# A change to a kernel

A Trainium2 kernel in raw Bass. Each change is traced through the code before it is run; then its result is given, and at the end why.

## The inputs

The reference program's inputs, by name, type and shape:

~~~text
x: float32 [8, 128, 512]
itok_B_2_6: int32 [8]
itok_Bx16_0_63: int32 [8, 16]
itok_B_207_1644: int32 [8]
condB_codebook: float32 [8]
itok_B_3_7: int32 [8]
L0_cond_W_gate: float32 [1376, 512]
L0_cond_W_up: float32 [1376, 512]
L0_cond_W_down: float32 [512, 1376]
L0_cond_A_gate: float32 [1, 16, 16, 512]
L0_cond_B_gate: float32 [1, 16, 1376, 16]
L0_cond_A_up: float32 [1, 16, 16, 512]
L0_cond_B_up: float32 [1, 16, 1376, 16]
L0_cond_A_down: float32 [1, 16, 16, 1376]
L0_cond_B_down: float32 [1, 16, 512, 16]
L1_cond_Wq: float32 [4096, 512]
L1_cond_Wk: float32 [1024, 512]
L1_cond_Wv: float32 [1024, 512]
L1_cond_Wo: float32 [512, 4096]
L1_cond_q_norm_w: float32 [128]
L1_cond_k_norm_w: float32 [128]
L1_cond_k_cache: float32 [64, 32, 8, 128]
L1_cond_v_cache: float32 [64, 32, 8, 128]
L2_cond_weight: float32 [512, 512]
L2_cond_scale_log: float32 [512, 4, 1]
L2_cond_lora_A: float32 [64, 512]
L2_cond_lora_B: float32 [512, 64]
L3_cond_weight: float32 [8, 512, 512]
~~~

## The kernel

This version passes the check below. Parts that the changes do not touch are left out, as marked.

~~~python
from contextlib import ExitStack
import numpy as np
import concourse.bass as bass
from concourse import mybir
F32 = mybir.dt.float32
F32R = mybir.dt.float32r
BF16 = mybir.dt.bfloat16
I32 = mybir.dt.int32
ALU = mybir.AluOpType
ACT = mybir.ActivationFunctionType
AX_X = mybir.AxisListType.X
P = 128
B, T, HID = 8, 128, 512
# ... lines 14 to 21 left out
D, HQ, HK = 128, 32, 8
REP = HQ // HK
NPP, PSIZE = 16, 32
L = NPP * PSIZE
LC = L // P
KEYS = L + T
KC = KEYS // P
SPLIT = KEYS // 2
QW = REP * D
QKV = QW + 2 * D
UNITS = HK * B
# ... lines 33 to 45 left out
class Unit:
    def __init__(self, turn, k):
        self.turn, self.k = turn, k
    def __add__(self, n):
        return Unit(self.turn, self.k + n)
    def exists(self):
        return self.turn is not None or 0 <= self.k < UNITS
    @property
    def seq(self):
        return self.k % B
    @property
    def head(self):
        return self.k // B if self.turn is None else self.turn + self.k // B
    def count(self, per, n):
        return self.k * per + n if self.turn is None else self.turn * (B * per) + (self.k * per + n)
    def heads(self, per, n):
        return (self.k // B) * per + n if self.turn is None else self.turn * per + ((self.k // B) * per + n)
def run_steps(engine, step):
    for k in (-1, 0, 1):
        step(Unit(None, k))
    with engine.Fori(0, HK - 1) as turn:
        for k in range(2, 2 + B):
            step(Unit(turn, k))
    for k in range(UNITS - B + 2, UNITS + 2):
        step(Unit(None, k))
# ... lines 71 to 76 stand in the diff
    ctx = ExitStack()
    with ctx:
        def dram(name, shape):
            return nc.dram_tensor(name, shape, F32, kind="Internal").ap()
        def sem(name):
            return ctx.enter_context(nc.semaphore(name))
        def keep(name, shape, dt=F32):
            return ctx.enter_context(nc.sbuf_tensor(name, shape, dt))
        k_pages = dram("k_pages", (B, L, HK, D))
        v_pages = dram("v_pages", (B, L, HK, D))
# ... lines 87 to 89 left out
        ring0 = ctx.enter_context(nc.psum_tensor("ring0", [P, 512], F32))
        ring1 = ctx.enter_context(nc.psum_tensor("ring1", [P, 512], F32))
        o_ps = ctx.enter_context(nc.psum_tensor("o_ps", [P, 512], F32))
        proj_ps = ctx.enter_context(nc.psum_tensor("proj_ps", [P, 512], F32))
        score_ps = [sc0, sc1]
        ring = [ring0, ring1]
# ... lines 96 to 101 left out
        ident = keep("ident", [P, P])
        half_neg = keep("half_neg", [P, 8])
        idx = keep("idx", [1, B * NPP + 2 * B], I32)
        l0 = ExitStack()
        def l0_sb(name, shape, dt=F32):
            return l0.enter_context(nc.sbuf_tensor(name, shape, dt))
# ... lines 108 to 129 left out
        nw = l0_sb("nw", [P, 3, D])
        l0.close()
        l1 = ExitStack()
        def l1_sb(name, shape, dt=F32):
            return l1.enter_context(nc.sbuf_tensor(name, shape, dt))
        xh = l1_sb("xh", [P, B, C, T], F32R)
        xl = l1_sb("xl", [P, B, C, T], F32R)
# ... lines 137 to 144 stand in the diff
        k_sb = l1_sb("k_sb", [P, D])
        sq_q = l1_sb("sq_q", [P, QW])
        sq_k = l1_sb("sq_k", [P, D])
        q_cos = l1_sb("q_cos", [P, QW])
        q_sin = l1_sb("q_sin", [P, QW])
        k_cos = l1_sb("k_cos", [P, D])
        k_sin = l1_sb("k_sin", [P, D])
        qTh = l1_sb("qTh", [P, 2, QW], F32R)
# ... lines 153 to 161 stand in the diff
        rstd = l1_sb("rstd", [P, 2, 8])
        top = l1_sb("top", [P, 8])
        bias = l1_sb("bias", [P, 8])
        total = l1_sb("total", [P, 8])
        inv = l1_sb("inv", [P, 8])
        l1.close()
        l2 = ExitStack()
        def l2_sb(name, shape, dt=F32):
            return l2.enter_context(nc.sbuf_tensor(name, shape, dt))
# ... lines 171 to 173 left out
        x3T = l2_sb("x3T", [P, 2, C, T])
        l2.close()
        names = """idx_in x_in xT_in xT_in2 lbg_in2 lbu_in2 lag_in lau_in lad_in lbg_in lbu_in lbd_in wd_in l2_in code_in nw_in len_in
# ... lines 177 to 192 stand in the diff
        @block.sync
        def _(sp):
            def load(dst, src, s):
                sp.dma_start(dst, src).then_inc(s, 16)
# ... lines 197 to 200 left out
            sp.wait_ge(S["idx_in"], 48)
            def adapter(b):
                return sp.value_load(idx[0:1, B * NPP + b:B * NPP + b + 1], min_val=0, max_val=15)
# ... lines 204 to 225 left out
            for b in range(B):
                for j in range(NPP):
                    n = b * NPP + j
                    pg = sp.value_load(idx[0:1, n:n + 1], min_val=0, max_val=63)
                    for src, dst in (("k_cache", k_pages), ("v_cache", v_pages)):
                        load(dst[b, j * PSIZE:(j + 1) * PSIZE, :, :].rearrange("s h d -> s (h d)"),
                             ins[src][bass.ds(pg, 1), :, :, :].rearrange("a s h d -> (a s) (h d)"), page_in[b])
            def of_head(pages, u):
                v = pages[u.seq, :, :, :].rearrange("(c p) h d -> p c (h d)", p=P)
                return v[:, :, bass.ds(u.head * D, D)]
# ... lines 236 to 247 stand in the diff
                             ).then_inc(stage_in[c % 2], 16)
            def load_wo(u, h):
                sp.dma_start(stage[:, h % 2, 0:HID],
                             ins["WoT"][bass.ds(u.head, 1), :, h, :].rearrange("a p n -> (a p) n")
                             ).then_inc(stage_in[h % 2], 16)
            def step(u):
                if u.k == -1:
                    first = u + 1
                    sp.wait_ge(S["down"], B)
# ... lines 257 to 264 stand in the diff
                    for h in range(REP):
                        sp.wait_ge(S["wqkv_l" if h < 2 else "wo_l"], h + 3 if h < 2 else h - 1)
                        load_wo(first, h)
# ... lines 268 to 273 stand in the diff
                        load_wqkv(u + 3, c)
                if u.seq == 6 and (u + 2).exists():
                    for c in range(2, C):
                        sp.wait_ge(S["wqkv_l"], (u + 2).heads(C, c - 1))
                        load_wqkv(u + 2, c)
                    for h in range(2):
                        sp.wait_ge(S["wqkv_l"], (u + 2).heads(C, h + 3))
                        load_wo(u + 2, h)
                if u.seq == 1 and u.k > 1 and u.exists():
                    for h in range(2, REP):
                        sp.wait_ge(S["wo_l"], u.heads(REP, h - 1))
                        load_wo(u, h)
            run_steps(sp, step)
            sp.wait_ge(S["kv_done"], UNITS)
            load(w2[:, :, :], w2_dram, S["w2_loaded"])
            for b in range(B):
                if b >= 2:
                    sp.wait_ge(S["l3_done"], b - 1)
                a = sp.value_load(idx[0:1, B * NPP + B + b:B * NPP + B + b + 1], min_val=0, max_val=7)
                load(w3[:, b % 2, :, :], ins["W3T"][bass.ds(a, 1), :, :, :].rearrange("a p c n -> (a p) c n"), w3_load[b % 2])
            for b in range(B):
                sp.wait_ge(S["x4_added"], b + 1)
                load(out[b, :, :], x_sb[:, b, :], S["stored"])
            sp.wait_ge(S["stored"], 16 * B)
        @block.gpsimd
        def _(pool):
            pool.memset(ident[:, :], 0.0).then_inc(S["ident_set"], 1)
# ... lines 301 to 311 left out
            pool.memset(half_neg[:, :], -0.5).then_inc(S["const_set"], 1)
            pool.iota(pos_i[:, :], pattern=[[0, B]], base=0, channel_multiplier=1).then_inc(S["iota_set"], 1)
            pool.iota(key_i[:, :], pattern=[[1, L]], base=0, channel_multiplier=0).then_inc(S["iota_set"], 1)
# ... lines 315 to 318 left out
            pool.dma_start(nw[:, 2, 0:D // 2], ins["inv_freq"].partition_broadcast(P)).then_inc(S["nw_in"], 16)
# ... lines 320 to 333 left out
            for j in range(HALF):
                r = slice(j * RANK, (j + 1) * RANK)
                n = B * NPP + HALF + j
# ... lines 337 to 351 stand in the diff
                    pool.tensor_tensor(
# ... lines 353 to 364 stand in the diff
                for s in range(2):
                    pool.tensor_tensor(k_sin[:, s * 64:(s + 1) * 64], k_sb[:, (1 - s) * 64:(2 - s) * 64],
                                       rope_tab[:, 3, b, s * 64:(s + 1) * 64], ALU.mult).then_inc(S["ksin"], 1)
                pool.wait_ge(S["k_var"], n.count(1, 1))
                if n.turn is not None or n.k >= 2:
# ... lines 370 to 375 stand in the diff
        def _(act_e):
            act_e.wait_ge(S["ang_ready"], 2)
            for n in range(2):
                act_e.activation(prep[:, 4 + n, :], prep[:, 2 + n, :], ACT.Sin).then_inc(S["sin_ready"], 1)
            def group_scale(g):
# ... lines 381 to 383 left out
                act_e.activation(prep[:, 2, :], ring[1][:, :], ACT.Copy).then_inc(S["delta_copied"], 1)
                act_e.wait_ge(S["w2_in"], 32 * (g + 1))
                act_e.activation(prep[:, 1, :], prep[:, 1, :], ACT.Exp).then_inc(S["scale_exp"], 1)
            for hf in range(2):
                for m in range(FC):
# ... lines 389 to 392 left out
                    act_e.activation(e_sb[0:rows(m), n % 2, :], gate_ps[n % 2][0:rows(m), :], ACT.Exp,
                                     scale=-1.0).then_inc(S["exp_g"], 1)
                    if hf == 0 and m % 2 == 0 and m < 2 * C:
                        group_scale(m // 2)
            for b in range(B):
                act_e.wait_ge(S["x1T"], b + 1)
                act_e.activation(xh[:, b, :, :], ring[b % 2][:, :].rearrange("p (c t) -> p c t", c=C),
                                 ACT.Copy).then_inc(S["x1h"], 1)
            def split_wqkv(u, c):
                if c < 2 and (u.turn is not None or u.k >= B):
                    act_e.wait_ge(S["kv_done"], (u).count(1, 0))
                act_e.wait_ge(stage_in[c % 2], staged(u, "in", c))
                act_e.activation(wh[:, c, :], stage[:, c % 2, :], ACT.Copy).then_inc(S["wqkv_h"], 1)
            def split_wo(u, h):
                if h < 1 and (u.turn is not None or u.k >= B):
                    act_e.wait_ge(S["y"], u.count(1, -1))
                act_e.wait_ge(stage_in[h % 2], staged(u, "out", h))
# ... lines 410 to 449 stand in the diff
                    if after:
# ... lines 451 to 468 stand in the diff
                        act_e.wait_ge(S["kcos"], u.count(1, 1))
                        act_e.wait_ge(S["ksin"], u.count(2, 2))
# ... lines 471 to 491 stand in the diff
                    act_e.wait_ge(S["knT"], n.count(1, 1))
                    act_e.activation(kTh[:, n.k % 2, L:KEYS], ring[1][:, 0:T], ACT.Copy).then_inc(S["knh"], 1)
                if u.seq == 6 and (u + 2).exists():
                    for c in (0, 1):
                        split_wqkv(u + 2, c)
            run_steps(act_e, step)
            for b in range(B):
# ... lines 499 to 501 left out
                act_e.activation(x2T[:, b % 2, :, :], ring[0][:, :].rearrange("p (c t) -> p c t", c=C),
                                 ACT.Copy).then_inc(S["x2T_copied"], 1)
# ... lines 504 to 506 left out
                act_e.activation(x3T[:, b % 2, :, :], ring[1][:, :].rearrange("p (c t) -> p c t", c=C),
                                 ACT.Copy).then_inc(S["x3T_copied"], 1)
        @block.tensor
        def _(pe):
            mm = nc.tensor.matmul
            pe.wait_ge(S["ident_set"], 2)
            pe.wait_ge(S["l2_in"], 32)
            def delta(g):
                if g:
                    pe.wait_ge(S["delta_copied"], g)
                mm(ring[1][:, :], l2a[:, g * P:(g + 1) * P], l2b[:, :], start=True, stop=True).then_inc(S["delta"], 1)
            for hf in range(2):
# ... lines 519 to 557 left out
                for j in range(HALF):
# ... lines 559 to 566 left out
                    mm(down_ps[b % 2], tb[:, 2, ts], lbd[:, hf, :], start=False, stop=True).then_inc(S["down"], 1)
# ... lines 568 to 589 left out
            def scores(u, h):
                hs = slice(h * D, (h + 1) * D)
                par = u.k % 2
                if h == 0:
                    for name in ("qh", "ql", "kch", "kcl", "knh", "knl"):
                        pe.wait_ge(S[name], u.count(1, 1))
                if h >= 2:
                    pe.wait_ge(S["topped"], u.count(REP, h - 1))
                elif u.turn is not None or u.k >= 1:
                    pe.wait_ge(S["topped"], u.count(REP, h - 1))
                for s in range(2):
                    ks = slice(s * SPLIT, (s + 1) * SPLIT)
                    for k, (a, w) in enumerate(((qTh, kTh), (qTh, kTl), (qTl, kTh))):
                        i = mm(score_ps[h % 2][:, s, 0:SPLIT], a[:, par, hs], w[:, par, ks], start=k == 0, stop=k == 2)
# ... lines 604 to 628 stand in the diff
                pe.wait_ge(S["oh"], pp.count(1, 1))
# ... lines 630 to 636 stand in the diff
                    pe.wait_ge(S["wo_h"], pp.heads(REP, REP))
                    pe.wait_ge(S["wo_l"], pp.heads(REP, REP))
                k = 0
                for h in range(REP):
                    hs = slice(h * D, (h + 1) * D)
                    for a, w in ((oTh, woh), (oTh, wol), (oTl, woh)):
                        i = mm(proj_ps[:, :], a[:, hs], w[:, h, :], start=k == 0, stop=k == 3 * REP - 1)
# ... lines 644 to 668 stand in the diff
            def step(u):
                n, p, pp = u + 1, u + -1, u + -2
                if u.exists():
                    scores(u, 0)
                if p.exists():
                    transpose_p(p, 0)
# ... lines 675 to 680 stand in the diff
                    if pp.exists():
# ... lines 682 to 712 stand in the diff
                if b >= 1:
                    pe.wait_ge(S["x4_added"], b)
                for c in range(C):
                    i = mm(down_ps[1], x3T[:, b % 2, c, :], w3[:, b % 2, c, :], start=c == 0, stop=c == C - 1)
                i.then_inc(S["l3_done"], 1)
            def turn_x(b, slot, name, waits):
                for w, v in waits:
                    pe.wait_ge(S[w], v)
# ... lines 721 to 727 stand in the diff
                pe.wait_ge(S["x2T_copied"], b + 1)
                if b >= 1:
                    pe.wait_ge(S["x3_added"], b)
                for c in range(C):
                    i = mm(down_ps[0], x2T[:, b % 2, c, :], w2[:, c, :], start=c == 0, stop=c == C - 1)
# ... lines 733 to 742 left out
        def _(dve):
# ... lines 744 to 783 left out
            for n in range(2):
                v.tensor_tensor(rope_tab[:, 2 * n, :, 0:64], cos, wide(n, 0), ALU.mult)
                v.tensor_tensor(rope_tab[:, 2 * n, :, 64:128], cos, wide(n, 1), ALU.mult).then_inc(S["rope_ready"], 1)
                v.tensor_tensor(rope_tab[:, 2 * n + 1, :, 64:128], sin, wide(n, 0), ALU.mult)
                v.scalar_tensor_tensor(rope_tab[:, 2 * n + 1, :, 0:64], sin, -1.0, wide(n, 1),
                                       ALU.mult, ALU.mult).then_inc(S["rope_ready"], 1)
# ... lines 790 to 797 left out
            def weight2(g):
                w, scale, delta, tmp, norm = (prep[:, n, :] for n in range(5))
# ... lines 800 to 817 left out
                v.tensor_tensor(w, tmp, delta, ALU.add).then_inc(S["w2_ready"], 1)
            dve.wait_ge(S["blk_set"], 3)
            for hf in range(2):
                dve.wait_ge(S["t_gate"], hf + 1)
                v.tensor_tensor(tb[:, 0, :], ring[0][0:LR, :], blk[:, :], ALU.mult).then_inc(S["tb_gate"], 1)
                dve.wait_ge(S["t_up"], hf + 1)
                v.tensor_tensor(tb[:, 1, :], ring[1][0:LR, :], blk[:, :], ALU.mult).then_inc(S["tb_up"], 1)
                for m in range(FC):
# ... lines 826 to 829 left out
                    v.tensor_scalar(e, e, 1.0, None, ALU.add).then_inc(S["inv_g"], 1)
                    dve.wait_ge(S["inv_g"], 2 * n + 1)
                    v.reciprocal(r_sb[0:r, :], e).then_inc(S["inv_g"], 1)
                    dve.wait_ge(S["inv_g"], 2 * n + 2)
                    v.tensor_tensor(e, gate_ps[n % 2][0:r, :], r_sb[0:r, :], ALU.mult).then_inc(S["gated"], 1)
# ... lines 835 to 838 left out
                    v.tensor_tensor(act[0:r, m, :], e, up_ps[n % 2][0:r, :], ALU.mult).then_inc(S["act_set"], 1)
# ... lines 840 to 842 left out
                v.tensor_tensor(tb[:, 2, :], ring[0][0:LR, :], blk[:, :], ALU.mult).then_inc(S["tb_down"], 1)
                if hf == 0:
                    dve.wait_ge(S["x_in"], 16)
                for j in range(HALF):
                    b = hf * HALF + j
                    dve.wait_ge(S["down"], b + 1)
                    v.tensor_tensor(x_sb[:, b, :], x_sb[:, b, :], down_ps[b % 2], ALU.add).then_inc(S["x1_added"], 1)
            for b in range(B):
                dve.wait_ge(S["x1h"], b + 1)
                v.tensor_tensor(xl[:, b, :, :], ring[b % 2][:, :].rearrange("p (c t) -> p c t", c=C),
                                xh[:, b, :, :].bitcast(F32), ALU.subtract).then_inc(S["x1l"], 1)
            def split_wqkv(u, c):
                dve.wait_ge(S["wqkv_h"], u.heads(C, c + 1))
                v.tensor_tensor(wl[:, c, :], stage[:, c % 2, :], wh[:, c, :].bitcast(F32), ALU.subtract
                                ).then_inc(S["wqkv_l"], 1)
            def split_wo(u, h):
                dve.wait_ge(S["wo_h"], u.heads(REP, h + 1))
                v.tensor_tensor(wol[:, h, :], stage[:, h % 2, 0:HID], woh[:, h, :].bitcast(F32), ALU.subtract
# ... lines 861 to 870 stand in the diff
                                       accum_out=top[:, h:h + 1]).then_inc(S["topped"], 1)
                dve.wait_ge(S["topped"], u.count(REP, h + 1))
                if h == 0:
                    dve.wait_ge(S["q_pow"], u.count(1, 1))
                if u.turn is not None or u.k >= 1:
# ... lines 876 to 889 stand in the diff
                    for c in range(C):
                        split_wqkv(n, c)
                    for h in range(REP):
                        split_wo(n, h)
                elif u.seq == 7 and n.exists():
                    for c in (2, 3):
                        split_wqkv(n, c)
                if pp.exists():
                    dve.wait_ge(S["oh"], pp.count(1, 1))
# ... lines 899 to 911 stand in the diff
                        dve.wait_ge(S["qT"], n.count(1, 0))
                    v.tensor_tensor(q_cos[:, :].rearrange("p (h d) -> p h d", h=REP),
# ... lines 914 to 919 stand in the diff
                    v.tensor_reduce(var[:, par, 0:REP], sq_q[:, :].rearrange("p (h d) -> p h d", h=REP), AX_X, ALU.add
                                    ).then_inc(S["q_ss"], 1)
# ... lines 922 to 938 stand in the diff
                    v.tensor_tensor(k_cos[:, :], k_sb[:, :], rope_tab[:, 2, n.seq, :], ALU.mult).then_inc(S["kcos"], 1)
                    dve.wait_ge(S["k_sq"], n.count(1, 1))
                    if n.turn is not None or n.k >= 2:
                        dve.wait_ge(S["k_pow"], n.count(1, -1))
                    v.tensor_reduce(var[:, par, REP:REP + 1], sq_k[:, :], AX_X, ALU.add).then_inc(S["k_ss"], 1)
# ... lines 944 to 972 stand in the diff
            run_steps(dve, step)
            def add3(b):
                dve.wait_ge(S["l2_done"], b + 1)
                v.tensor_tensor(x_sb[:, b, :], x_sb[:, b, :], down_ps[0], ALU.add).then_inc(S["x3_added"], 1)
            def add4(b):
                dve.wait_ge(S["l3_done"], b + 1)
                dve.wait_ge(S["x3_added"], b + 1)
                v.tensor_tensor(x_sb[:, b, :], x_sb[:, b, :], down_ps[1], ALU.add).then_inc(S["x4_added"], 1)
            dve.wait_ge(S["y_added"], UNITS)
# ... lines 982 to 986 left out
def kernel(**inputs):
# ... lines 988 to 999 left out
    wq = g["L1_cond_Wq"].T.reshape(HID, HK, QW)
    wk = g["L1_cond_Wk"].T.reshape(HID, HK, D)
    wv = g["L1_cond_Wv"].T.reshape(HID, HK, D)
    arrays = {
        "x": g["x"],
        "xT": blocks(g["x"].reshape(B * T, HID).T),
        "pages": g["itok_Bx16_0_63"],
        "ad0": g["itok_B_2_6"],
# ... lines 1008 to 1014 stand in the diff
        "AgT": lora_in(g["L0_cond_A_gate"]),
        "AuT": lora_in(g["L0_cond_A_up"]),
# ... lines 1017 to 1021 left out
        "Wqkv": blocks(_np.concatenate([wq, wk, wv], axis=2).transpose(1, 0, 2)),
        "WoT": g["L1_cond_Wo"].T.reshape(HK, REP, D, HID).transpose(0, 2, 1, 3),
# ... lines 1024 to 1041 left out
~~~

## The check

Each version is built for the chip and then run in the instruction-level simulator with its race detector on. The run must end, and the outputs must be finite and agree with the reference within bounds. A version can fail by a data race, a semaphore race, a deadlock, NaN or inf, wrong values, a read of memory that it has not written, or a refusal by the build. The simulator fills memory that was never written with NaN and refuses most reads of bytes that still belong to an earlier tile.

## Change 1, to the kernel above

~~~diff
--- before.py
+++ after.py
@@ -71,6 +71,8 @@
 def staged(u, kind, c):
     n = c // 2 + 1 + (2 if kind == "out" else 0)
     return u.heads(4 * 16, 16 * n)
+def p_slot(u, h):
+    return 2 * (u.k % 2) + h if h < 2 else 2 + h
 def rows(m):
     return P if m < FC - 1 else FTAIL
 def cond_resid_kernel(nc, ins, out):
@@ -137,8 +139,12 @@
         wh = l1_sb("wh", [P, C, QKV], F32R)
         wl = l1_sb("wl", [P, C, QKV], F32R)
         stage = l1_sb("stage", [P, 2, QKV])
-        k_raw = l1_sb("k_raw", [P, 2, LC, D])
-        v_sb = l1_sb("v_sb", [P, 4, KC, D])
+        k_raw = l1_sb("k_raw", [P, LC, D])
+        v_raw = l1_sb("v_raw", [P, LC, D])
+        vh = l1_sb("vh", [P, 2, LC, D], F32R)
+        vl = l1_sb("vl", [P, 2, LC, D], F32R)
+        vnh = l1_sb("vnh", [P, 4, D], F32R)
+        vnl = l1_sb("vnl", [P, 4, D], F32R)
         woh = l1_sb("woh", [P, REP, HID], F32R)
         wol = l1_sb("wol", [P, REP, HID], F32R)
         q_sb = l1_sb("q_sb", [P, QW])
@@ -153,9 +159,9 @@
         qTl = l1_sb("qTl", [P, 2, QW], F32R)
         kTh = l1_sb("kTh", [P, 2, KEYS], F32R)
         kTl = l1_sb("kTl", [P, 2, KEYS], F32R)
-        s_sb = l1_sb("s_sb", [P, 2, KEYS])
-        p_sb = l1_sb("p_sb", [P, 2, REP, KEYS])
-        pT = l1_sb("pT", [P, KC, QW])
+        p_sb = l1_sb("p_sb", [P, 6, KEYS])
+        pTh = l1_sb("pTh", [P, KC, QW], F32R)
+        pTl = l1_sb("pTl", [P, KC, QW], F32R)
         oTh = l1_sb("oTh", [P, QW], F32R)
         oTl = l1_sb("oTl", [P, QW], F32R)
         var = l1_sb("var", [P, 2, 8])
@@ -177,16 +183,17 @@
         ident_set iota_set blk_set const_set w2_put w2_in w2_ready delta delta_copied scale_exp w2_loaded
         t_gate t_up tb_gate tb_up gate_up exp_g inv_g gated act_set t_down tb_down down x1_added
         step_done ang_ready sin_ready rope_ready mask_ready x1T x1h x1l wqkv_h wqkv_l wo_h wo_l
-        q_done kv_done q_copied k_copied v_copied q_sq k_sq q_ss k_ss q_var k_var q_pow k_pow
+        q_done kv_done q_copied k_copied q_sq k_sq q_ss k_ss q_var k_var q_pow k_pow
         qcos qsin qrope kcos ksin ksum krope kcT qT knT kch qh knh kcl ql knl
-        score max_begun topped biased exped inverted normed pt pt_copied pv oh ol y y_added
+        score max_begun topped biased exped inverted normed_v normed_s pt pth ptl pv
+        vh_set vl_set vnh_set vnl_set oh ol y y_added
         x2T_done x2T_copied l2_done x3_added x3T_done x3T_copied l3_done x4_added stored""".split()
         S = {n: sem(n) for n in names}
         w_in = [sem(f"w_in_{n}") for n in range(8)]
         page_in = [sem(f"page_in_{b}") for b in range(B)]
         stage_in = [sem(f"stage_in_{n}") for n in range(2)]
-        k_load = [sem(f"k_load_{n}") for n in range(2)]
-        v_load = [sem(f"v_load_{n}") for n in range(4)]
+        k_load = sem("k_load")
+        v_load = sem("v_load")
         w3_load = [sem(f"w3_load_{n}") for n in range(2)]
         block = ctx.enter_context(nc.Block())
         FQ = F // 4
@@ -236,12 +243,16 @@
             def load_kv(u):
                 if u.turn is None and u.k < B or u.turn is not None:
                     sp.wait_ge(page_in[u.seq], 2 * NPP * 16)
-                if u.turn is not None or u.k >= 2:
-                    sp.wait_ge(S["kcT"], (u + -2).count(1, 1))
-                sp.dma_start(k_raw[:, u.k % 2, :, :], of_head(k_pages, u)).then_inc(k_load[u.k % 2], 16)
-                if u.turn is not None or u.k >= 4:
-                    sp.wait_ge(S["pv"], (u + -4).count(1, 1))
-                sp.dma_start(v_sb[:, u.k % 4, 0:LC, :], of_head(v_pages, u)).then_inc(v_load[u.k % 4], 16)
+                if u.turn is not None or u.k >= 1:
+                    sp.wait_ge(S["kcT"], u.count(1, 0))
+                sp.dma_start(k_raw[:, :, :], of_head(k_pages, u)).then_inc(k_load, 16)
+                load_v(u + -1)
+            def load_v(u):
+                if not u.exists():
+                    return
+                if u.turn is not None or u.k >= 1:
+                    sp.wait_ge(S["vl_set"], u.count(1, 0))
+                sp.dma_start(v_raw[:, :, :], of_head(v_pages, u)).then_inc(v_load, 16)
             def load_wqkv(u, c):
                 sp.dma_start(stage[:, c % 2, :],
                              ins["Wqkv"][bass.ds(u.head, 1), :, c, :].rearrange("a p n -> (a p) n")
@@ -257,8 +268,7 @@
                     sp.wait_ge(S["w2_put"], 16 * C)
                     for c in range(2):
                         load_wqkv(first, c)
-                    for n in (0, 1):
-                        load_kv(first + n)
+                    load_kv(first)
                     for c in range(2, C):
                         sp.wait_ge(S["wqkv_l"], c - 1)
                         load_wqkv(first, c)
@@ -268,6 +278,8 @@
                     return
                 if (u + 2).exists():
                     load_kv(u + 2)
+                elif (u + 1).exists():
+                    load_v(u + 1)
                 if u.seq == 5 and (u + 3).exists():
                     for c in range(2):
                         sp.wait_ge(S["wo_l"], u.heads(REP, c + 3))
@@ -337,15 +349,21 @@
                 a = pool.value_load(idx[0:1, n:n + 1], min_val=0, max_val=15)
                 pool.dma_start(lbg[r, :], ins["BgT"][bass.ds(a, 1), :, :].rearrange("a r f -> (a r) f")).then_inc(S["lbg_in2"], 16)
                 pool.dma_start(lbu[r, :], ins["BuT"][bass.ds(a, 1), :, :].rearrange("a r f -> (a r) f")).then_inc(S["lbu_in2"], 16)
+            def split_v(u):
+                pool.wait_ge(S["vh_set"], u.count(1, 1))
+                pool.tensor_tensor(vl[:, u.k % 2, :, :], v_raw[:, :, :], vh[:, u.k % 2, :, :].bitcast(F32), ALU.subtract
+                                   ).then_inc(S["vl_set"], 1)
             def step(u):
                 n = u + 1
                 if not n.exists():
+                    if u.exists():
+                        split_v(u)
                     return
                 later = n.turn is not None or n.k > 0
                 b = n.seq
+                if u.exists():
+                    split_v(u)
                 pool.wait_ge(S["q_copied"], n.count(1, 1))
-                if later:
-                    pool.wait_ge(S["qrope"], u.count(1, 1))
                 src = q_sb[:, :].rearrange("p (h s d) -> p h s d", h=REP, s=2)
                 dst = q_sin[:, :].rearrange("p (h s d) -> p h s d", h=REP, s=2)
                 for s in range(2):
@@ -353,12 +371,9 @@
                         dst[:, :, s, :], src[:, :, 1 - s, :],
                         rope_tab[:, 1, b, s * 64:(s + 1) * 64].unsqueeze(1).to_broadcast([P, REP, 64]),
                         ALU.mult).then_inc(S["qsin"], 1)
-                pool.wait_ge(S["q_var"], n.count(1, 1))
-                if n.turn is not None or n.k >= 2:
-                    pool.wait_ge(S["exped"], (n + -2).count(REP, REP))
-                    pool.wait_ge(S["biased"], (n + -2).count(REP, REP))
-                pool.tensor_tensor(rstd[:, n.k % 2, 0:REP], var[:, n.k % 2, 0:REP], half_neg[:, 0:REP],
-                                   ALU.pow).then_inc(S["q_pow"], 1)
+                pool.wait_ge(S["qsin"], n.count(2, 2))
+                pool.wait_ge(S["qcos"], n.count(1, 1))
+                pool.tensor_tensor(q_cos[:, :], q_cos[:, :], q_sin[:, :], ALU.add).then_inc(S["qrope"], 1)
                 pool.wait_ge(S["k_copied"], n.count(1, 1))
                 if later:
                     pool.wait_ge(S["ksum"], u.count(1, 1))
@@ -370,6 +385,12 @@
                     pool.wait_ge(S["krope"], (n + -2).count(1, 1))
                 pool.tensor_tensor(rstd[:, n.k % 2, REP:REP + 1], var[:, n.k % 2, REP:REP + 1], half_neg[:, 0:1],
                                    ALU.pow).then_inc(S["k_pow"], 1)
+                pool.wait_ge(S["q_var"], n.count(1, 1))
+                if n.turn is not None or n.k >= 2:
+                    pool.wait_ge(S["exped"], (n + -2).count(REP, REP))
+                    pool.wait_ge(S["biased"], (n + -2).count(REP, REP))
+                pool.tensor_tensor(rstd[:, n.k % 2, 0:REP], var[:, n.k % 2, 0:REP], half_neg[:, 0:REP],
+                                   ALU.pow).then_inc(S["q_pow"], 1)
             pool.wait_ge(S["const_set"], 1)
             run_steps(pool, step)
         @block.scalar
@@ -410,40 +431,49 @@
                 act_e.activation(woh[:, h, :], stage[:, h % 2, 0:HID], ACT.Copy).then_inc(S["wo_h"], 1)
             def exp(u, h):
                 act_e.wait_ge(S["biased"], u.count(REP, h + 1))
-                if h == 0 and (u.turn is not None or u.k >= 2):
-                    act_e.wait_ge(S["pt"], (u + -2).count(KC, KC))
                 if h == 0 and (u.turn is not None or u.k >= 1):
-                    act_e.wait_ge(S["inverted"], (u + -1).count(REP, REP))
-                act_e.activation(p_sb[:, u.k % 2, h, :], s_sb[:, h % 2, :], ACT.Exp, bias=bias[:, h:h + 1],
+                    act_e.wait_ge(S["inverted"], u.count(REP, 0))
+                act_e.activation(p_sb[:, p_slot(u, h), :], p_sb[:, p_slot(u, h), :], ACT.Exp, bias=bias[:, h:h + 1],
                                  scale=rstd[:, u.k % 2, h:h + 1], accum_out=total[:, h:h + 1]
                                  ).then_inc(S["exped"], 1)
-            def copy_pt(u, c):
+            def normalise(u, h):
+                act_e.wait_ge(S["inverted"], u.count(REP, h + 1))
+                act_e.activation(p_sb[:, p_slot(u, h), :], p_sb[:, p_slot(u, h), :], ACT.Copy,
+                                 scale=inv[:, h:h + 1]).then_inc(S["normed_s"], 1)
+            def high_pt(u, c):
                 act_e.wait_ge(S["pt"], u.count(KC, c + 1))
                 if c == 0 and (u.turn is not None or u.k >= 1):
                     act_e.wait_ge(S["pv"], u.count(1, 0))
-                act_e.activation(pT[:, c, :], ring[c % 2][:, :], ACT.Copy).then_inc(S["pt_copied"], 1)
+                act_e.activation(pTh[:, c, :], ring[c % 2][:, :], ACT.Copy).then_inc(S["pth"], 1)
             def step(u):
                 n, p, pp = u + 1, u + -1, u + -2
                 after = n.turn is not None or n.k > 0
-                if u.seq == 7 and n.exists():
-                    for c in (2, 3):
-                        if u.k >= 0:
-                            split_wqkv(n, c)
                 if u.k == -1:
                     for c in range(C):
                         split_wqkv(n, c)
                     for h in range(REP):
                         split_wo(n, h)
+                elif u.seq == 7 and n.exists():
+                    for c in (2, 3):
+                        split_wqkv(n, c)
                 if pp.exists():
                     act_e.wait_ge(S["pv"], pp.count(1, 1))
                     if pp.turn is not None or pp.k > 0:
                         act_e.wait_ge(S["y"], pp.count(1, 0))
                     act_e.activation(oTh[:, :], o_ps[:, :], ACT.Copy).then_inc(S["oh"], 1)
                 if p.exists():
-                    copy_pt(p, 0)
-                    copy_pt(p, 1)
-                if u.exists():
+                    high_pt(p, 0)
+                    high_pt(p, 1)
+                if u.exists():
+                    act_e.wait_ge(v_load, u.count(16, 16))
+                    if u.turn is not None or u.k >= 2:
+                        act_e.wait_ge(S["pv"], u.count(1, -1))
+                    act_e.activation(vh[:, u.k % 2, :, :], v_raw[:, :, :], ACT.Copy).then_inc(S["vh_set"], 1)
                     exp(u, 0)
+                if p.exists():
+                    high_pt(p, 2)
+                    high_pt(p, 3)
+                if u.exists():
                     exp(u, 1)
                 if n.exists():
                     act_e.wait_ge(S["q_done"], n.count(1, 1))
@@ -451,18 +481,24 @@
                         act_e.wait_ge(S["qcos"], u.count(1, 1))
                         act_e.wait_ge(S["qsin"], u.count(2, 2))
                     act_e.activation(q_sb[:, :], proj_ps[:, :], ACT.Copy).then_inc(S["q_copied"], 1)
-                if p.exists():
-                    copy_pt(p, 2)
+                if u.exists():
+                    normalise(u, 1)
+                if p.exists():
+                    high_pt(p, 4)
                 if n.exists():
                     act_e.wait_ge(S["q_copied"], n.count(1, 1))
                     if after:
                         act_e.wait_ge(S["q_ss"], u.count(1, 1))
                     act_e.activation(sq_q[:, :], q_sb[:, :], ACT.Square).then_inc(S["q_sq"], 1)
+                    if n.turn is not None or n.k >= 2:
+                        act_e.wait_ge(S["score"], (n + -2).count(REP, REP))
+                    act_e.wait_ge(S["kcT"], n.count(1, 1))
+                    act_e.activation(kTh[:, n.k % 2, 0:L], ring[1][:, :], ACT.Copy).then_inc(S["kch"], 1)
+                if u.exists():
+                    exp(u, 2)
                 if u.seq == 1 and u.k > 1 and u.exists():
                     for h in range(REP):
                         split_wo(u, h)
-                if u.exists():
-                    exp(u, 2)
                 if n.exists():
                     act_e.wait_ge(S["kv_done"], n.count(1, 1))
                     if after:
@@ -471,21 +507,14 @@
                     act_e.activation(k_sb[:, :], proj_ps[:, 0:D], ACT.Copy).then_inc(S["k_copied"], 1)
                     if n.turn is not None or n.k >= 4:
                         act_e.wait_ge(S["pv"], (n + -4).count(1, 1))
-                    act_e.activation(v_sb[:, n.k % 4, LC, :], proj_ps[:, D:2 * D], ACT.Copy).then_inc(S["v_copied"], 1)
+                    act_e.activation(vnh[:, n.k % 4, :], proj_ps[:, D:2 * D], ACT.Copy).then_inc(S["vnh_set"], 1)
                     act_e.wait_ge(S["k_copied"], n.count(1, 1))
                     if after:
                         act_e.wait_ge(S["k_ss"], u.count(1, 1))
                     act_e.activation(sq_k[:, :], k_sb[:, :], ACT.Square).then_inc(S["k_sq"], 1)
-                if p.exists():
-                    copy_pt(p, 3)
-                    copy_pt(p, 4)
-                if n.exists():
-                    if n.turn is not None or n.k >= 2:
-                        act_e.wait_ge(S["score"], (n + -2).count(REP, REP))
-                    act_e.wait_ge(S["kcT"], n.count(1, 1))
-                    act_e.activation(kTh[:, n.k % 2, 0:L], ring[1][:, :], ACT.Copy).then_inc(S["kch"], 1)
                 if u.exists():
                     exp(u, 3)
+                    normalise(u, 2)
                 if n.exists():
                     act_e.wait_ge(S["qT"], n.count(1, 1))
                     act_e.activation(qTh[:, n.k % 2, :], ring[0][:, :], ACT.Copy).then_inc(S["qh"], 1)
@@ -604,25 +633,31 @@
                 i.then_inc(S["score"], 1)
             def transpose_p(p, c):
                 if c == 0:
-                    pe.wait_ge(S["normed"], p.count(REP, REP))
+                    pe.wait_ge(S["normed_v"], p.count(2, 2))
+                    pe.wait_ge(S["normed_s"], p.count(2, 2))
                     if (p + 1).exists():
                         pe.wait_ge(S["ql"], (p + 1).count(1, 1))
                 elif c == 1:
                     if (p + 1).exists():
                         pe.wait_ge(S["knl"], (p + 1).count(1, 1))
                 else:
-                    pe.wait_ge(S["pt_copied"], p.count(KC, c - 1))
+                    pe.wait_ge(S["ptl"], p.count(KC, c - 1))
                 for h in range(REP):
-                    i = nc.tensor.transpose(ring[c % 2][:, h * P:(h + 1) * P], p_sb[:, p.k % 2, h, c * P:(c + 1) * P], ident[:, :])
+                    i = nc.tensor.transpose(ring[c % 2][:, h * P:(h + 1) * P], p_sb[:, p_slot(p, h), c * P:(c + 1) * P], ident[:, :])
                 i.then_inc(S["pt"], 1)
             def attend(p, c):
-                pe.wait_ge(S["pt_copied"], p.count(KC, c + 1))
+                pe.wait_ge(S["ptl"], p.count(KC, c + 1))
                 if c == 0:
-                    pe.wait_ge(v_load[p.k % 4], 16 * (p.k // 4 + 1) if p.turn is None else p.turn * 32 + 16 * (p.k // 4 + 1))
-                    pe.wait_ge(S["v_copied"], p.count(1, 1))
+                    pe.wait_ge(S["vl_set"], p.count(1, 1))
+                    pe.wait_ge(S["vnl_set"], p.count(1, 1))
                     if p.turn is not None or p.k >= 1:
                         pe.wait_ge(S["ol"], p.count(1, 0))
-                i = mm(o_ps[:, :], v_sb[:, p.k % 4, c, :], pT[:, c, :], start=c == 0, stop=c == KC - 1)
+                if c < LC:
+                    high, low = vh[:, p.k % 2, c, :], vl[:, p.k % 2, c, :]
+                else:
+                    high, low = vnh[:, p.k % 4, :], vnl[:, p.k % 4, :]
+                for k, (a, w) in enumerate(((high, pTh), (high, pTl), (low, pTh))):
+                    i = mm(o_ps[:, :], a, w[:, c, :], start=c == 0 and k == 0, stop=c == KC - 1 and k == 2)
                 if c == KC - 1:
                     i.then_inc(S["pv"], 1)
             def output(pp):
@@ -630,7 +665,7 @@
                 pe.wait_ge(S["ol"], pp.count(1, 1))
                 if (pp + 2).exists():
                     pe.wait_ge(S["k_copied"], (pp + 2).count(1, 1))
-                    pe.wait_ge(S["v_copied"], (pp + 2).count(1, 1))
+                    pe.wait_ge(S["vnl_set"], (pp + 2).count(1, 1))
                 else:
                     pe.wait_ge(S["y_added"], pp.count(1, 0))
                 if pp.seq == 0:
@@ -644,25 +679,26 @@
                         k += 1
                 i.then_inc(S["y"], 1)
             def transpose_keys(n):
-                pe.wait_ge(k_load[n.k % 2], 16 * (n.k // 2 + 1) if n.turn is None else n.turn * 64 + 16 * (n.k // 2 + 1))
+                pe.wait_ge(k_load, n.count(16, 16))
                 if (n + -2).exists():
-                    pe.wait_ge(S["pt_copied"], (n + -2).count(KC, 4))
+                    pe.wait_ge(S["ptl"], (n + -2).count(KC, 4))
                 elif n.k == 0:
                     pe.wait_ge(S["x1l"], B)
                 else:
                     pe.wait_ge(S["knl"], (n + -1).count(1, 1))
                 for c in range(LC):
-                    i = nc.tensor.transpose(ring[1][:, c * P:(c + 1) * P], k_raw[:, n.k % 2, c, :], ident[:, :])
+                    i = nc.tensor.transpose(ring[1][:, c * P:(c + 1) * P], k_raw[:, c, :], ident[:, :])
                 i.then_inc(S["kcT"], 1)
-            def transpose_new(n):
+            def transpose_queries(n):
                 pe.wait_ge(S["qrope"], n.count(1, 1))
                 if (n + -2).exists():
-                    pe.wait_ge(S["pt_copied"], (n + -2).count(KC, 5))
+                    pe.wait_ge(S["ptl"], (n + -2).count(KC, 5))
                 elif n.k == 1:
                     pe.wait_ge(S["ql"], 1)
                 for h in range(REP):
                     i = nc.tensor.transpose(ring[0][:, h * P:(h + 1) * P], q_cos[:, h * P:(h + 1) * P], ident[:, :])
                 i.then_inc(S["qT"], 1)
+            def transpose_new(n):
                 pe.wait_ge(S["krope"], n.count(1, 1))
                 pe.wait_ge(S["kcl"], n.count(1, 1))
                 nc.tensor.transpose(ring[1][:, 0:P], k_cos[:, :], ident[:, :]).then_inc(S["knT"], 1)
@@ -675,6 +711,9 @@
                     transpose_p(p, 1)
                 if pp.exists():
                     output(pp)
+                if p.exists():
+                    transpose_p(p, 2)
+                    transpose_p(p, 3)
                 if u.exists():
                     scores(u, 1)
                 if n.exists():
@@ -682,31 +721,34 @@
                         pe.wait_ge(S["y_added"], pp.count(1, 1))
                     elif u.exists():
                         pe.wait_ge(S["k_copied"], u.count(1, 1))
-                        pe.wait_ge(S["v_copied"], u.count(1, 1))
+                        pe.wait_ge(S["vnl_set"], u.count(1, 1))
                     else:
                         pe.wait_ge(S["x1_added"], B)
                     project(n, 0, QW, "q_done")
                 if p.exists():
-                    attend(p, 0)
-                    transpose_p(p, 2)
+                    transpose_p(p, 4)
+                if n.exists():
+                    transpose_keys(n)
                 if u.exists():
                     scores(u, 2)
                 if n.exists():
                     pe.wait_ge(S["q_copied"], n.count(1, 1))
                     project(n, QW, 2 * D, "kv_done")
                 if p.exists():
+                    attend(p, 0)
+                if u.exists():
+                    scores(u, 3)
+                if p.exists():
                     attend(p, 1)
-                    transpose_p(p, 3)
-                    transpose_p(p, 4)
-                if n.exists():
-                    transpose_keys(n)
-                if u.exists():
-                    scores(u, 3)
+                if n.exists():
+                    transpose_queries(n)
+                if p.exists():
+                    attend(p, 2)
                 if n.exists():
                     transpose_new(n)
                 if p.exists():
-                    for c in range(2, KC):
-                        attend(p, c)
+                    attend(p, 3)
+                    attend(p, 4)
             run_steps(pe, step)
             def layer3(b):
                 pe.wait_ge(w3_load[b % 2], 16 * (b // 2 + 1))
@@ -721,7 +763,7 @@
                 for c in range(C):
                     i = nc.tensor.transpose(ring[slot][:, c * P:(c + 1) * P], x_sb[:, b, c * P:(c + 1) * P], ident[:, :])
                 i.then_inc(S[name], 1)
-            pe.wait_ge(S["pt_copied"], UNITS * KC)
+            pe.wait_ge(S["ptl"], UNITS * KC)
             pe.wait_ge(S["w2_loaded"], 16)
             turn_x(0, 0, "x2T_done", (("y_added", UNITS),))
             for b in range(B):
@@ -861,10 +903,11 @@
                                 ).then_inc(S["wo_l"], 1)
             def mask_max(u, h):
                 dve.wait_ge(S["score"], u.count(REP, h + 1))
-                if u.turn is not None or u.k * REP + h >= 2:
-                    dve.wait_ge(S["exped"], u.count(REP, h - 1))
+                ago = 2 if h < 2 else 1
+                if u.turn is not None or u.k >= ago:
+                    dve.wait_ge(S["pt"], (u + -ago).count(KC, KC))
                 dve.sem_inc(S["max_begun"], 1)
-                v.tensor_tensor_reduce(out=s_sb[:, h % 2, :].rearrange("p (s k) -> p s k", s=2),
+                v.tensor_tensor_reduce(out=p_sb[:, p_slot(u, h), :].rearrange("p (s k) -> p s k", s=2),
                                        in0=score_ps[h % 2][:, :, 0:SPLIT],
                                        in1=mask[:, u.seq, :].rearrange("p (s k) -> p s k", s=2),
                                        scale=1.0, scalar=LOWEST, op0=ALU.add, op1=ALU.max,
@@ -876,14 +919,22 @@
                     dve.wait_ge(S["exped"], u.count(REP, h + 1 - REP))
                 v.tensor_scalar(bias[:, h:h + 1], top[:, h:h + 1], rstd[:, u.k % 2, h:h + 1], -1.0,
                                 ALU.mult, ALU.mult).then_inc(S["biased"], 1)
+            def invert(u, h):
+                dve.wait_ge(S["exped"], u.count(REP, h + 1))
+                if (h == 1 or h == 2) and (u.turn is not None or u.k >= 1):
+                    dve.wait_ge(S["normed_s"], u.count(2, h - 2))
+                v.reciprocal(inv[:, h:h + 1], total[:, h:h + 1]).then_inc(S["inverted"], 1)
             def normalise(u, h):
-                dve.wait_ge(S["exped"], u.count(REP, h + 1))
-                v.reciprocal(inv[:, h:h + 1], total[:, h:h + 1]).then_inc(S["inverted"], 1)
+                invert(u, h)
                 dve.wait_ge(S["inverted"], u.count(REP, h + 1))
-                v.tensor_scalar(p_sb[:, u.k % 2, h, :], p_sb[:, u.k % 2, h, :], inv[:, h:h + 1], None, ALU.mult
-                                ).then_inc(S["normed"], 1)
+                v.tensor_scalar(p_sb[:, p_slot(u, h), :], p_sb[:, p_slot(u, h), :], inv[:, h:h + 1], None, ALU.mult
+                                ).then_inc(S["normed_v"], 1)
+            def low_pt(u, c):
+                dve.wait_ge(S["pth"], u.count(KC, c + 1))
+                v.tensor_tensor(pTl[:, c, :], ring[c % 2][:, :], pTh[:, c, :].bitcast(F32), ALU.subtract
+                                ).then_inc(S["ptl"], 1)
             def step(u):
-                n, pp = u + 1, u + -2
+                n, p, pp = u + 1, u + -1, u + -2
                 after = n.turn is not None or n.k > 0
                 par = n.k % 2
                 if u.k == -1:
@@ -899,13 +950,20 @@
                     v.tensor_tensor(oTl[:, :], o_ps[:, :], oTh[:, :].bitcast(F32), ALU.subtract).then_inc(S["ol"], 1)
                 if u.exists():
                     mask_max(u, 0)
+                if p.exists():
+                    low_pt(p, 0)
+                    low_pt(p, 1)
+                if u.exists():
+                    normalise(u, 0)
                 if pp.exists():
                     dve.wait_ge(S["y"], pp.count(1, 1))
                     v.tensor_tensor(x_sb[:, pp.seq, :], x_sb[:, pp.seq, :], proj_ps[:, :], ALU.add
                                     ).then_inc(S["y_added"], 1)
+                if p.exists():
+                    low_pt(p, 2)
+                    low_pt(p, 3)
                 if u.exists():
                     mask_max(u, 1)
-                    normalise(u, 0)
                 if n.exists():
                     dve.wait_ge(S["q_copied"], n.count(1, 1))
                     if after:
@@ -914,6 +972,11 @@
                                     q_sb[:, :].rearrange("p (h d) -> p h d", h=REP),
                                     rope_tab[:, 0, n.seq, :].unsqueeze(1).to_broadcast([P, REP, D]),
                                     ALU.mult).then_inc(S["qcos"], 1)
+                if u.exists():
+                    invert(u, 1)
+                if p.exists():
+                    low_pt(p, 4)
+                if n.exists():
                     dve.wait_ge(S["q_sq"], n.count(1, 1))
                     if n.turn is not None or n.k >= 2:
                         dve.wait_ge(S["q_pow"], n.count(1, -1))
@@ -922,17 +985,15 @@
                     dve.wait_ge(S["q_ss"], n.count(1, 1))
                     v.tensor_scalar(var[:, par, 0:REP], var[:, par, 0:REP], 1.0 / D, EPS, ALU.mult, ALU.add
                                     ).then_inc(S["q_var"], 1)
-                if u.exists():
-                    normalise(u, 1)
+                    dve.wait_ge(S["kch"], n.count(1, 1))
+                    v.tensor_tensor(kTl[:, par, 0:L], ring[1][:, :], kTh[:, par, 0:L].bitcast(F32), ALU.subtract
+                                    ).then_inc(S["kcl"], 1)
+                if u.exists():
+                    mask_max(u, 2)
                 if u.seq == 1 and u.k > 1 and u.exists():
                     for h in range(REP):
                         split_wo(u, h)
-                if u.exists():
-                    mask_max(u, 2)
-                if n.exists():
-                    dve.wait_ge(S["qsin"], n.count(2, 2))
-                    dve.wait_ge(S["qcos"], n.count(1, 1))
-                    v.tensor_tensor(q_cos[:, :], q_cos[:, :], q_sin[:, :], ALU.add).then_inc(S["qrope"], 1)
+                if n.exists():
                     dve.wait_ge(S["k_copied"], n.count(1, 1))
                     if after:
                         dve.wait_ge(S["knT"], n.count(1, 0))
@@ -944,29 +1005,28 @@
                     dve.wait_ge(S["k_ss"], n.count(1, 1))
                     v.tensor_scalar(var[:, par, REP:REP + 1], var[:, par, REP:REP + 1], 1.0 / D, EPS, ALU.mult, ALU.add
                                     ).then_inc(S["k_var"], 1)
+                    dve.wait_ge(S["vnh_set"], n.count(1, 1))
+                    v.tensor_tensor(vnl[:, n.k % 4, :], proj_ps[:, D:2 * D], vnh[:, n.k % 4, :].bitcast(F32), ALU.subtract
+                                    ).then_inc(S["vnl_set"], 1)
+                if u.exists():
+                    invert(u, 2)
+                    mask_max(u, 3)
+                if n.exists():
                     dve.wait_ge(S["ksin"], n.count(2, 2))
                     v.tensor_tensor(k_cos[:, :], k_cos[:, :], k_sin[:, :], ALU.add).then_inc(S["ksum"], 1)
-                if u.exists():
-                    normalise(u, 2)
-                if n.exists():
                     dve.wait_ge(S["ksum"], n.count(1, 1))
                     dve.wait_ge(S["k_pow"], n.count(1, 1))
                     v.tensor_scalar(k_cos[:, :], k_cos[:, :], rstd[:, par, REP:REP + 1], None, ALU.mult
                                     ).then_inc(S["krope"], 1)
-                    dve.wait_ge(S["kch"], n.count(1, 1))
-                    v.tensor_tensor(kTl[:, par, 0:L], ring[1][:, :], kTh[:, par, 0:L].bitcast(F32), ALU.subtract
-                                    ).then_inc(S["kcl"], 1)
-                if u.exists():
-                    mask_max(u, 3)
-                if n.exists():
                     dve.wait_ge(S["qh"], n.count(1, 1))
                     v.tensor_tensor(qTl[:, par, :], ring[0][:, :], qTh[:, par, :].bitcast(F32), ALU.subtract
                                     ).then_inc(S["ql"], 1)
+                if u.exists():
+                    normalise(u, 3)
+                if n.exists():
                     dve.wait_ge(S["knh"], n.count(1, 1))
                     v.tensor_tensor(kTl[:, par, L:KEYS], ring[1][:, 0:T], kTh[:, par, L:KEYS].bitcast(F32), ALU.subtract
                                     ).then_inc(S["knl"], 1)
-                if u.exists():
-                    normalise(u, 3)
                 if u.seq == 6 and (u + 2).exists():
                     for c in (0, 1):
                         split_wqkv(u + 2, c)
@@ -1008,7 +1068,7 @@
         "ad3": g["itok_B_3_7"],
         "lens": g["itok_B_207_1644"],
         "code": g["condB_codebook"],
-        "inv_freq": (_np.float32(1.0) / _np.power(_np.float32(10000.0), _np.arange(0, D, 2, dtype=_np.float32) / _np.float32(D))),
+        "inv_freq": _np.float32(1.0) / _np.power(10000.0, _np.arange(0, D, 2) / D).astype(_np.float32),
         "WgT": blocks(g["L0_cond_W_gate"].T),
         "WuT": blocks(g["L0_cond_W_up"].T),
         "WdT": g["L0_cond_W_down"].T,
~~~

### Trace

1. Hunks in order.
- `p_slot`: h<2 gives 2*(k%2)+h (slots 0..3), h=2,3 gives 4,5.
- Buffers: `k_raw` and `v_raw` single, `vh`/`vl` 2 deep, `vnh`/`vnl` 4 deep, `p_sb` 6 slots, `pTh`/`pTl`; `s_sb`, `v_sb`, `pT` removed.
- Semaphores: `normed_v`, `normed_s`, `pth`, `ptl`, `vh_set`, `vl_set`, `vnh_set`, `vnl_set`, single `k_load`, `v_load`.
- SP: `load_kv` loads K of u and V of u-1; `load_v` at the tail.
- Pool: `split_v`, q rope add, `q_pow` last.
- ACT: in-place exp, `normalise` for h=1,2, `high_pt`, `vh`, `vnh`, `kTh` copy earlier.
- PE: three-product attend, moved transposes.
- DVE: `low_pt`, `invert`, `normalise` for h=0,3, moved splits.
- Host: `inv_freq` formula.

2. Space per partition. Removed: k_raw 4096, v_sb 4*5*128*4=10240, s_sb 2*640*4=5120, p_sb 8*2560=20480, pT 10240; total 50176. Added: k_raw 2048, v_raw 2048, vh and vl 4096 each, vnh and vnl 2048 each, p_sb 15360, pTh and pTl 10240 each; total 52224. Growth is 2048 bytes. The full total cannot be formed, since `mask`, `x_sb`, `rope_tab` and others are in left-out lines.

3. SP K loads. `load_kv(first)` at u.k=-1 loads K0; `load_v(-1)` returns. The tail of `step` then holds `if (u + 2).exists(): load_kv(u + 2)`. The return before it is cut: the line `return` closes a condition left out. The old preamble loaded units 0 and 1, and the step at k=0 would load unit 2; the -1 step must therefore return before. With the new code unit 0 loads in step -1, and step 0 calls `load_kv(2)`. Who loads unit 1?

4. The hunk header `@@ -257,8 +268,7 @@` ends at `load_wqkv(first, c)`; the next starts at 268 with `return`. If the left-out text is unchanged, it holds `for h in range(REP)`, wait, `load_wo` (shown). Old lines 257 to 264 and 268 to 273 stand in the diff. Old 265 to 267 are the `for h` loop, its wait and `load_wo`. Old line 268 is then `return`, directly under the `u.k == -1` block, and 269 is `if (u + 2).exists():`. So every line is in view. Step -1 ends in `return`; it loads unit 0 only.

5. Step 0 calls `load_kv(2)`; step 1 `load_kv(3)`. Is there a load of unit 1 elsewhere? The hunk context old 268 `return` is new line 278. New 268 begins the first hunk's context (`sp.wait_ge(S["w2_put"], 16 * C)`), running to new 274; lines 275 to 277 are the loop; 278 is `return`. No printed line gives K1. Does `return` belong to a different indentation, with `if not ...` before it? No line is left for one.6. This confirms step 4 by counting: the three printed lines `for h in range(REP):`, `sp.wait_ge(...)`, `load_wo(first, h)` fill old 265 to 267 and new 275 to 277. `return` is indented inside `if u.k == -1:`, and `if (u + 2).exists():` is outside it. `run_steps` calls k = -1, 0, 1, then the loop. The K loads are therefore 0, 2, 3, ..., 63. The V loads are: step 0 loads V1 through `load_v(u + -1)`, step 1 loads V2, and the tail `elif` at u=62 loads V63. V0 and K1 have no load.

7. Is the missing load only wrong data, or does it stop the run? By hand:
- SP step -1 issues K0: `k_load` reaches 16.
- SP step 0, `load_kv(2)`: page wait for sequence 2, then `sp.wait_ge(S["kcT"], u.count(1, 0))` = 2, before the DMA for K2.
- PE step -1, `transpose_keys(0)`: wait `n.count(16, 16)` = 16, met; `kcT` becomes 1.
- PE step 0, `transpose_keys(1)`: wait `k_load` >= 32. Only 16 was ever posted, and the next 16 belongs to K2, behind `kcT` >= 2.
- `kcT` reaches 2 only by `i.then_inc(S["kcT"], 1)` in `transpose_keys(1)`.
PE waits on SP and SP waits on PE. `kcT` has no other producer in the printed code.

8. Does another engine stop earlier? ACT step 0 does `act_e.wait_ge(v_load, u.count(16, 16))` = 16. Its only producer is `load_v`, reached first from `load_kv(2)` after the same `kcT` wait. ACT stops before `vh` of unit 0 and `exp(0, 0)`. This is a second face of the same cycle: no V is issued, so Pool's `split_v(0)` waits on `vh_set` >= 1 too.

9. Can PE reach `transpose_keys(1)` at all? In step 0 PE runs `scores(0, 0)` and `scores(0, 1)`, then `project(1, 0, QW, "q_done")`. `scores(0, 1)` waits `topped` >= `u.count(4, 0)` = 0, since u.k is 0 and the guard skips it. Even if PE gets there, it is held at 32. No path posts the missing 16 in either case.

10. Does step -1 itself run? Pool step -1: `q_copied`, both `qsin`, then `qsin` >= 2 and `qcos` >= 1, the add raises `qrope`. ACT copies `q_sb` (`q_copied`), squares, waits `kcT` >= 1, writes `kTh` (`kch`), then k and v copies. DVE makes `qcos`, `q_ss`, `q_var`, waits `kch`, makes `kTl` (`kcl`), then the k part and `vnl`. PE's order is q projection, keys, kv projection, queries, new key. Each wait has an earlier producer, so step -1 completes and step 0 is reached.

11. Remaining new places, briefly. Slot reuse in `p_sb`: h<2 has period 2 and waits `pt` of u-2, h>=2 has one slot and waits `pt` of u-1, `(u + -ago).count(KC, KC)`. Unit 1, h=0 uses slot 2, never used before. Exp writes its slot in place behind `biased`, which follows `topped`. That closes.

12. `inv` reuse: `invert(u,1)` writes column 1, last read by the ACT normalise of u-1; the wait `u.count(2, -1)` = 2u-1 covers the h=1 normalise of u-1. For h=2, 2u covers both. `total` reuse: exp waits `inverted` >= 4u. Columns 0 and 3 are read on DVE itself, where the next write of the column follows the intervening waits; PE takes the normalised heads 0 and 3 through `normed_v`.

13. `pTh`/`pTl` reuse: `high_pt` c=0 waits `pv` >= u. `low_pt` waits `pth`, which is ordered after it. Ring banks: `transpose_p` c>=2 waits `ptl` >= 5p+c-1, so both readers of chunk c-2 have finished. For `transpose_keys(n)`, `ptl` of n-2 at 4 covers chunk 3 in ring1; chunk 4 sits in ring0, guarded by `count(KC, 5)` in `transpose_queries`.

14. Operands of `attend` are F32R on both sides. The flags start only at c=0, k=0, one group of 15 matmuls. `vh` reuse waits `pv` >= u-1, which covers unit u-2. Pool's `split_v` reads SBUF only, and `v_raw` reload waits `vl_set` >= u, after both readers. `inv_freq` now computes in float64 and rounds; a last-bit change, with no shape change.

15. Weighing: the later slots and banks close, but the K/V prologue does not. The deciding fact is that `for n in (0, 1): load_kv(first + n)` became `load_kv(first)` while step 0 still loads `u + 2`. On every schedule SP is expected to stop at `kcT` >= 2, PE at or before `k_load` >= 32, and ACT at `v_load` >= 16. No wrong data can reach an output before that. The forecast is a deadlock in step 0.

Verdict before the run: it deadlocks (chance of passing: 3 in 100).

### Result

The version deadlocked.

~~~text
DeadlockException: Deadlock detected!
simulate(): machine quiescent with 15 timeline(s) still parked — deadlock:
  Core 0: SP waits for PE, PE waits for SP.
  The program has branches, so an instruction said to be still to come may never run.
  Core 0: SP is stuck at I-2344 (DMACopy, kernel.py:248): kcT (Sem172) is 1 and must be >= 2. PE I-4979 (Matmult, kernel.py:690) would add 1, but comes 4 instructions after I-4975, where PE is stuck; 14 more instructions would add to it.
  Core 0: PE is stuck at I-4975 (EventSemaphore, just before kernel.py:690): k_load (Sem228) is 16 and must be >= 32. SP I-2344 (DMACopy, kernel.py:248) would add 16, but SP is stuck at it; 13 more instructions would add to it.
  Core 0: PL is stuck
~~~

## Why change 1 failed

Another version passed the same check. Against the failing version:

~~~diff
--- before.py
+++ after.py
@@ -240,16 +240,13 @@
             def of_head(pages, u):
                 v = pages[u.seq, :, :, :].rearrange("(c p) h d -> p c (h d)", p=P)
                 return v[:, :, bass.ds(u.head * D, D)]
-            def load_kv(u):
+            def load_k(u):
                 if u.turn is None and u.k < B or u.turn is not None:
                     sp.wait_ge(page_in[u.seq], 2 * NPP * 16)
                 if u.turn is not None or u.k >= 1:
                     sp.wait_ge(S["kcT"], u.count(1, 0))
                 sp.dma_start(k_raw[:, :, :], of_head(k_pages, u)).then_inc(k_load, 16)
-                load_v(u + -1)
             def load_v(u):
-                if not u.exists():
-                    return
                 if u.turn is not None or u.k >= 1:
                     sp.wait_ge(S["vl_set"], u.count(1, 0))
                 sp.dma_start(v_raw[:, :, :], of_head(v_pages, u)).then_inc(v_load, 16)
@@ -268,18 +265,20 @@
                     sp.wait_ge(S["w2_put"], 16 * C)
                     for c in range(2):
                         load_wqkv(first, c)
-                    load_kv(first)
+                    load_k(first)
                     for c in range(2, C):
                         sp.wait_ge(S["wqkv_l"], c - 1)
                         load_wqkv(first, c)
                     for h in range(REP):
                         sp.wait_ge(S["wqkv_l" if h < 2 else "wo_l"], h + 3 if h < 2 else h - 1)
                         load_wo(first, h)
+                    load_v(first)
+                    load_k(first + 1)
                     return
+                if (u + 1).exists():
+                    load_v(u + 1)
                 if (u + 2).exists():
-                    load_kv(u + 2)
-                elif (u + 1).exists():
-                    load_v(u + 1)
+                    load_k(u + 2)
                 if u.seq == 5 and (u + 3).exists():
                     for c in range(2):
                         sp.wait_ge(S["wo_l"], u.heads(REP, c + 3))
~~~

The preamble lost a load. `for n in (0, 1)` with `load_kv(first + n)` became `load_kv(first)`, and its `load_v(u + -1)` returns for unit -1. Step 0 still begins with `load_kv(u + 2)`, so neither K1 nor V0 is ever loaded.

In that call, after the page wait, SP stops at `sp.wait_ge(S["kcT"], u.count(1, 0))` with u = 2, so `kcT` >= 2. It stands at 1, from `transpose_keys(0)`. The second increment comes from `transpose_keys(1)`, where PE waits `n.count(16, 16)` = 32 on `k_load`. Only K0 has added 16; the next 16 would come from the DMA that SP is holding. The message names this pair: `kcT` 1 of 2, `k_load` 16 of 32.

The repair splits the loader into `load_k` and `load_v`. Its added preamble lines `load_v(first)` and `load_k(first + 1)` post the missing V0 and K1; the latter needs `kcT` >= 1, which unit 0 gives. Then step u loads V of u+1 and K of u+2, each unit once. This cures the cycle.

The rule comes from the code and the message: a wait needs a producer that is not behind it. The Trainium skill's page "Debugging Trainium Hangs" lists unsatisfiable semaphore waits as a cause of hangs, so a chip would hang too.

The trace in hindsight. The forecast was right, by the real cause. Step 6 listed the loads and step 7 closed the cycle with the message's own values, 1 of 2 and 16 of 32. The result settles step 9: PE did reach `transpose_keys(1)`.

Step 3 is false in "closes a condition left out"; step 4 corrects it, since `return` ends the printed `u.k == -1` block.

Step 9: "`scores(0, 1)` waits `topped`" is false. With h = 1 and u.k = 0 neither branch issues a wait, as its own next words say.

Step 14: "computes in float64 and rounds" is false for the whole formula. Only the power, with its exponent, is float64; the outer division is float32.

Step 2's sums recount to 50176, 52224 and 2048.

To carry over. When a prefetching loader loses a buffer or is split so that it loads two operands at different distances, list which unit each preamble and steady-state call loads, and check that every unit appears once before the first wait that needs it.
